# A change to a kernel

A Trainium2 kernel in raw Bass. Each change is traced through the code before it is run; then its result is given, and at the end why.

## The inputs

The reference program's inputs, by name, type and shape:

~~~text
x: float32 [64, 32, 128]
cond_1024: float32 [64, 128]
L0_cond_Wx: float32 [128, 128]
L0_cond_Wh: float32 [128, 128]
L0_cond_b: float32 [128]
L0_ffn_ws1: float32 [128, 128]
L0_ffn_bs1: float32 [128]
L0_ffn_ws2: float32 [128, 128]
L0_ffn_bs2: float32 [128]
L0_ffn_We1: float32 [31, 128, 128]
L0_ffn_Be1: float32 [31, 128]
L0_ffn_We2: float32 [31, 128, 128]
L0_ffn_Be2: float32 [31, 128]
L0_ffn_Wr: float32 [128, 31]
L0_ffn_br: float32 [31]
L1_cond_gate_w: float32 [384, 4]
L1_cond_gate_b: float32 [4]
L1_cond_time_w: float32 [128, 8]
L1_cond_time_b: float32 [8]
L1_cond_ew1: float32 [4, 128, 512]
L1_cond_eb1: float32 [4, 512]
L1_cond_ew2: float32 [4, 512, 128]
L1_cond_eb2: float32 [4, 128]
L1_cond_sw1: float32 [128, 512]
L1_cond_sb1: float32 [512]
L1_cond_sw2: float32 [512, 128]
L1_cond_sb2: float32 [128]
L1_ffn_gate_w: float32 [8, 128]
L1_ffn_w1: float32 [8, 128, 512]
L1_ffn_b1: float32 [8, 512]
L1_ffn_w2: float32 [8, 512, 128]
L1_ffn_b2: float32 [8, 128]
~~~

## The kernel

This version passes the check below. Parts that the changes do not touch are left out, as marked.

~~~python
from contextlib import ExitStack
import concourse.bass as bass
from concourse import mybir
ACT = mybir.ActivationFunctionType
ALU = mybir.AluOpType
AX = mybir.AxisListType.X
F32 = mybir.dt.float32
F32R = mybir.dt.float32r
BF16 = mybir.dt.bfloat16
I32 = mybir.dt.int32
U32 = mybir.dt.uint32
B, T, D = 64, 32, 128
NT = B * T
P = 128
TILES = NT // P
C0 = 512
J0 = NT // C0
C1 = 1024
E0, K0 = 31, 3
N0 = E0 + 1
EC, KC = 4, 2
NC_ = EC + 1
EF, KF = 8, 2
FC = 4
H = FC * P
GW = 32
T_HEAD = T_WRIST = T // 3
NEG = -3.0e38
TAKEN = 3.0e38
R_B0 = 0
R_BC = R_B0 + N0
R_BF = R_BC + NC_ * FC
R_YC = R_BF + EF * FC
R_GF = R_YC + NC_
ROWS = R_GF + EF
LAG0 = 5
N_SMALL = 14
Q1 = NT // C0
SEEN = {0: (0, NT), 1: (0, NT), 2: None, 3: (T_HEAD * B, NT), 4: (0, NT)}
def columns(e, q):
    a, b = q * C0, (q + 1) * C0
    if e == 2:
        lo, hi = T_HEAD * B, (T_HEAD + T_WRIST) * B
        spans = [(a, min(b, lo)), (max(a, hi), b)]
    else:
        lo, hi = SEEN[e]
        spans = [(max(a, lo), min(b, hi))]
    spans = [(s - a, t - a) for s, t in spans if s < t]
    assert len(spans) <= 1
    return spans[0] if spans else None
UNITS = [(0, q, 0, C0) for q in range(Q1)]
# ... lines 52 to 54 left out
NU = len(UNITS)
GROUPS = [(4 * q, 4, max(u for u in range(NU) if UNITS[u][1] == q)) for q in range(Q1 - 1)]
GROUPS += [(TILES - 4, 2, NU - 3), (TILES - 2, 2, NU - 1)]
NG = len(GROUPS)
ENDS = [g[2] for g in GROUPS]
LAG = 4
RING = 6
ITEMS = NU * FC
def cast_by_vector(u, f):
    return f == FC - 1 and u % 2 == 0
N_CAST = [sum(cast_by_vector(u, f) for u in range(n // FC + 1) for f in range(FC if u < n // FC else n % FC + 1))
          for n in range(ITEMS)]
def adds_upto(u):
    return sum(1 for a in ADDS if a <= u)
S1 = EF + 1
ROW = D + 1 + EF
TS = 256
STATIC = EF
DYN = NT * KF // TS - 1
NTAU = STATIC + DYN
RANKS = NT
N_PIECE = RANKS // P
AWAY = 1 << 20
XR = 16
KB = 1024
WR = 3
SPLIT1, SPLIT2 = 1, 8
def build(nc, x, cond, Wx, Wh, rb, ws1, bs1, ws2, bs2, We1, Be1, We2, Be2, Wr, br,
          cgw, cgb, ctw, ctb, ew1, eb1, ew2, eb2, sw1, sb1, sw2, sb2, fgw, fw1, fb1, fw2, fb2, out):
    ctx = ExitStack()
    with ctx:
        TOP = 207 * KB
        base = (nc.sbuf_base + 63) // 64 * 64
        ctx.enter_context(nc.sbuf_tensor("arena", [P, TOP // 4], F32))
        def at(name, offset, shape, dt):
            return nc.alloc_sbuf_tensor_at(name, shape, dt, offset=base + offset)
        free = [190 * KB + 896]
        def sb(name, shape, dt):
            size = 1
            for n in shape[1:]:
                size *= n
            size *= 2 if dt == BF16 else 4
            t = at(name, free[0], shape, dt)
            free[0] += (size + 31) // 32 * 32
            assert free[0] <= TOP, (name, free[0])
            return t
        def sem(name):
            return ctx.enter_context(nc.semaphore(name))
        x_f = at("x_f", 0, [P, NT], F32)
# ... lines 104 to 137 left out
        ysb = at("ysb", 82 * KB, [P, 3, 2, D], F32)
        bsb = at("bsb", 85 * KB, [P, 2, 2, D], F32)
# ... lines 140 to 142 left out
        empty9 = at("empty9", 176 * KB, [P, S1, ROW], F32)
# ... lines 144 to 159 left out
        wx = sb("wx", [D, D], F32)
# ... lines 161 to 224 left out
        g_f = sb("g_f", [P, 4, 2], F32)
        b1d = sb("b1d", [P, 2, FC], F32)
        ps = ctx.enter_context(nc.psum_tensor("ps", [P, 8, 512], F32))
        bank = lambda n: ps[:, n, :]
        gt_d = nc.dram_tensor("gt_d", (GW, NT), F32, kind="Internal").ap()
        disp = nc.dram_tensor("disp", (RANKS * S1, ROW), F32, kind="Internal").ap()
        out2 = nc.dram_tensor("out2_d", (NT, D), F32, kind="Internal").ap()
        disp_rs = disp.rearrange("(r s) c -> r s c", s=S1)
        disp_k = disp.rearrange("(k p s) c -> k p (s c)", p=P, s=S1)
# ... lines 234 to 248 left out
        s_fill = sem("s_fill")
# ... lines 250 to 264 left out
        s_away = sem("s_away")
# ... lines 266 to 348 left out
        s_g = sem("s_g")
        s_m2 = sem("s_m2")
        s_bs = sem("s_bs")
        s_yev = sem("s_yev")
# ... lines 353 to 358 left out
        def experts(eng, count, body):
            body(0, True, False)
            with eng.Fori(1, count - 1) as e:
                body(e, False, False)
            body(count - 1, False, True)
        def by_act(n):
            return n + 1 - N_CAST[n]
        def added(eng, t):
            eng.wait_ge(s_sa[t % 2], 32 * (t // 2 + 1))
        def xrow(t):
            return xrow_a[:, t, :, :] if t < XR else xrow_b[:, t - XR, :, :]
        def merge(eng, parts):
            added(eng, NTAU - 1)
            for k in parts:
                eng.dma_start(o1[:, 4 * k:4 * k + 4, :], out_p[:, 4 * k:4 * k + 4, :]).then_inc(s_o1[k], 16)
            for k in parts:
                eng.wait_ge(s_sum, k + 1)
                eng.dma_start(out_p[:, 4 * k:4 * k + 4, :], o1[:, 4 * k:4 * k + 4, :]).then_inc(s_fin, 16)
        def hid_at(t, f):
            return hid[:, 2 * (t % 2) + f // 2, TS * (f % 2):TS * (f % 2) + TS]
        def hid_pair(t, h):
            return hid[:, 2 * (t % 2) + h, :]
        def split_at(t, f, hi):
            if t % 3 == 2:
                return (hid2h if hi else hid2l)[:, f, :]
            return (hid_hi if hi else hid_lo)[:, 2 * (t % 3) + f // 2, TS * (f % 2):TS * (f % 2) + TS]
        def split_pair(t, h, hi):
            if t % 3 == 2:
                return (hid2h if hi else hid2l)[:, 2 * h:2 * h + 2, :].rearrange("p a b -> p (a b)")
            return (hid_hi if hi else hid_lo)[:, 2 * (t % 3) + h, :]
        @block.sync
        def _(sp):
            def quarter(q):
                for s in range(2):
                    sp.dma_start(nat[64 * s:64 * s + 64, 4 * q:4 * q + 4, :],
                                 x_v[s, :, 4 * q:4 * q + 4, :]).then_inc(s_x[q], 16)
# ... lines 395 to 439 left out
            def gates_of(i):
                for par in range(2):
                    sp.wait_ge(s_hg0, i * (2 * J0) + (par - 2) * J0)
                    sp.dma_start(G0[par][:], gt_d[bass.ds(i * 2 + (par - 1), 1), :].broadcast_to([P, NT])
                                 ).then_inc(s_g0[par], 16)
# ... lines 445 to 454 left out
            def wf_load(k):
                e, layer = k // 2, k % 2
                dst = rawf[:, k % WR, :]
                if layer == 0:
                    sp.dma_start(dst, fw1[e]).then_inc(s_wraw[k % WR], 16)
                else:
                    sp.dma_start(dst.rearrange("p (c f) -> p c f", f=P),
                                 fw2[e].rearrange("(c p) f -> p c f", p=P)).then_inc(s_wraw[k % WR], 16)
# ... lines 463 to 478 left out
            def load(t):
                rows_of = disp_rs[0:TS, t, :] if t < STATIC else disp[bass.ds(first_of[t - STATIC], TS, step=S1), :]
                sp.dma_start(xrow(t), rows_of.rearrange("(a p) c -> p a c", p=P)).then_inc(s_ld[t], 16)
            def weights(t):
                j = t - STATIC
                e = expert_of[j]
                if j >= 2:
                    sp.wait_ge(s_m1, 2 * (t - 2) + 2)
                    sp.wait_ge(s_rb, t - 1)
                else:
                    sp.wait_ge(s_wfl, 2 * EF)
                sp.dma_start(w1d[:, j % 2, :, :].bitcast(F32),
                             wf1[:, bass.ds(e, 1), :, :].rearrange("p o a b -> p (o a) b").bitcast(F32)
                             ).then_inc(s_w1d[j % 2], 16)
                sp.dma_start(b1d[:, j % 2, :], cols[:, bass.ds(e * FC + R_BF, FC)]).then_inc(s_w1d[j % 2], 16)
# ... lines 494 to 519 left out
        def _(pool):
            G = nc.gpsimd
# ... lines 522 to 529 left out
            def link(ins):
                made[0] += 1
                ins.then_inc(s_pk, 1)
                pool.wait_ge(s_pk, made[0])
# ... lines 534 to 544 left out
            def lo0(e, par, which):
                raw, hi, lo, s_hi, s_lo = ((raw1, w1h0, w1l0, s_w1hi0, s_w1lo0),
                                           (raw2, w2h0, w2l0, s_w2hi0, s_w2lo0))[which]
                pool.wait_ge(s_hi, e + 1)
                nc.gpsimd.tensor_tensor(lo[:, par, :], raw[:, bass.ds(e * D, D)], hi[:, par, :].bitcast(F32),
                                        ALU.subtract).then_inc(s_lo, 1)
# ... lines 551 to 559 left out
            for q in range(4):
                cut = slice(q * C0, (q + 1) * C0)
                pool.wait_ge(s_h, T)
                G.tensor_tensor(x_f[:, cut], x_f[:, cut], h_f[:, cut], ALU.add).then_inc(s_res, 1)
            lo0(1, 1, 1)
            for s in range(2):
# ... lines 566 to 568 left out
            def pair_lo0(i, more):
                lo0(i * 2, 0, 0)
                lo0(i * 2, 0, 1)
                lo0(i * 2 + 1, 1, 0)
                more(i)
                lo0(i * 2 + 1, 1, 1)
            def low_c1(i):
                e = bass.ds(i - SPLIT1, 1)
                pool.wait_ge(s_wch, i + (1 - SPLIT1))
                G.tensor_tensor(wc1[:, e, 1, :], rawc[:, e, :], wc1[:, e, 0, :].bitcast(F32),
                                ALU.subtract).then_inc(s_wcl, 1)
            def split_c2(i):
                e = bass.ds(i - SPLIT2, 1)
                G.tensor_copy(wc2[:, e, 0, :], rawc[:, e, :]).then_inc(s_wch, 1)
                pool.wait_ge(s_wch, i + (1 - SPLIT2 + NC_))
                G.tensor_tensor(wc2[:, e, 1, :], rawc[:, e, :], wc2[:, e, 0, :].bitcast(F32),
                                ALU.subtract).then_inc(s_wcl, 1)
# ... lines 586 to 593 left out
            pool.wait_ge(s_y0, 2 * J0)
            G.memset(empty9[:], 0.0).then_inc(s_rowz, 1)
            pool.wait_ge(s_rowz, 1)
            G.memset(empty9[:, :, D:D + 1].bitcast(I32), AWAY).then_inc(s_away, 1)
            with pool.Fori(SPLIT2 + NC_, N0 // 2) as i:
                pair_lo0(i, lambda i: None)
            def biases():
                pool.wait_ge(s_agg, 3)
                pool.wait_ge(s_xtp, Q1)
                G.memset(b2diag[:], 0.0).then_inc(s_b2z, 1)
            def scatter(g, i, k):
                G.indirect_dma_start(
                    out=disp, out_offset=bass.IndirectOffsetOnAxis(ap=idx[:, i, k:k + 1].bitcast(U32), axis=0),
                    in_=stage[:, i, :], in_offset=None, bounds_check=RANKS * S1 - 1, oob_is_err=False
                ).then_inc(s_disp, 16)
# ... lines 609 to 611 left out
            def send(most, ready):
                n = sent
                while n < len(to_send) and n < sent + most and to_send[n][0] < ready:
                    g, i, k = to_send[n]
                    if n == 0:
                        pool.wait_ge(s_fill, 16 * N_PIECE)
                    if n == 0 or to_send[n - 1][0] != g:
                        pool.wait_ge(s_idx, g + 1)
# ... lines 620 to 629 left out
            for t in range(NTAU):
                pool.wait_ge(s_yev, 2 * t + 2)
                if t == 0:
                    for k in range(2):
# ... lines 634 to 647 left out
        def _(act):
            A = nc.scalar
            act.dma_start(wx[:], Wx).then_inc(s_rnnw, 16)
            act.dma_start(rb_c[:], rb.unsqueeze(1)).then_inc(s_rnnw, 16)
            act.wait_ge(s_cond, 2)
            nc.scalar.activation(silu_e[:], cond2[:], ACT.Exp, scale=-1.0).then_inc(s_silue, 1)
            def route_exp(q, cut, n, shifts):
                act.wait_ge(s_shift, shifts)
                nc.scalar.activation(ex[:, cut, 0:n], g_r1[:, cut, 0:n], ACT.Exp).then_inc(s_ex, 1)
            def w_hi0(par, cut, which, first=False):
                raw, hi, s = ((raw1, w1h0, s_w1hi0), (raw2, w2h0, s_w2hi0))[which]
                act.wait_ge(s_w0, 64)
                if not first:
                    act.wait_ge(s_w0b, 32)
                nc.scalar.activation(hi[:, par, :], raw[:, cut], ACT.Copy).then_inc(s, 1)
            act.wait_ge(s_rnnw, 64)
            for t in range(T):
# ... lines 665 to 676 left out
            def item0(n, i, m, last):
# ... lines 678 to 684 left out
                if j == 0:
                    act.wait_ge(s_b0, e + 1)
                nc.scalar.activation(hid0[:, m % 4, :], bank(4 + m % 4), ACT.Gelu,
                                     bias=bias0_cur[:, e_par:e_par + 1]).then_inc(s_hid0, 1)
                if not (isinstance(n, int) and n == 0):
# ... lines 690 to 696 left out
            def hi0(n, m):
                if isinstance(n, int) and n < J0:
                    act.wait_ge(s_hid0, n + 1)
                    src = hid0
                else:
                    act.wait_ge(s_hg0, n - (J0 - 1))
                    src = yg0
                if not (isinstance(n, int) and n < 8):
                    act.wait_ge(s_y0, n - 7)
                nc.scalar.activation(hid_hi0[:, m % 8, :], src[:, m % 4, :], ACT.Copy).then_inc(s_hi0, 1)
            def pair0(i, first, last):
                for m in range(2 * J0):
                    item0(i * (2 * J0) + m, i, m, last)
            experts(act, N0 // 2, pair0)
            hi0(N_ITEMS0 - 1, 2 * J0 - 1)
            def x1_hi(q):
                cut = slice(q * C0, (q + 1) * C0)
                act.wait_ge(s_x1, q + 1)
                nc.scalar.activation(in_hi[:, cut], x_f[:, cut], ACT.Copy).then_inc(s_x1hi, 1)
            x1_hi(0)
            x1_hi(1)
            def tokens_out(g):
                i, n, _ = GROUPS[g]
                act.wait_ge(s_ctp, g + 1)
                A.activation(stage[:, i:i + n, 0:D], bank(3)[:, 0:n * D].rearrange("p (i d) -> p i d", d=D),
                             ACT.Copy).then_inc(s_ctk, 1)
            for u in range(NU):
                e, q, lo, hi = UNITS[u]
                for f in range(FC):
                    n = FC * u + f
                    src = bank(4 + n % 4)[:, lo:hi]
                    bias = cols[:, R_BC + e * FC + f:R_BC + e * FC + f + 1]
                    act.wait_ge(s_full, n + 1)
                    if n == 0:
                        act.wait_ge(s_cols, 1)
                    if n >= 4:
                        act.wait_ge(s_lo, n - 3)
                    A.activation(hid[:, n % 4, lo:hi], src, ACT.Gelu_apprx_tanh, bias=bias).then_inc(s_hid, 1)
                    if not cast_by_vector(u, f):
                        if n >= RING:
                            act.wait_ge(s_y, n - RING + 1)
                        A.activation(hid_hi[:, n % RING, lo:hi], src, ACT.Gelu_apprx_tanh,
                                     bias=bias).then_inc(s_hia, 1)
                    if n in (0, 1):
                        x1_hi(2 + n)
                    if 1 <= n <= N_PIECE:
                        if n == 1:
                            act.wait_ge(s_away, 1)
                        act.dma_start(disp_k[n - 1], empty9[:].rearrange("p s c -> p (s c)")).then_inc(s_fill, 16)
                    if n in (3, 6, 9, 12):
                        k = n // 3 - 1
                        act.wait_ge(s_xtp, k + 1)
                        if k >= 2:
                            act.wait_ge(s_base[k % 2], 32)
                        A.activation(xtok[:, k % 2, :, :], bank(3).rearrange("p (i d) -> p i d", d=D),
                                     ACT.Copy).then_inc(s_xte, 1)
                    if n == 10:
                        act.wait_ge(s_lac, 1)
                        A.activation(la[:], ps[:, 2, 0:EC], ACT.Copy).then_inc(s_la, 1)
                    if n == 11:
                        act.wait_ge(s_shc, 1)
                        A.activation(ex_c[:], sh_c[:], ACT.Exp).then_inc(s_exc, 1)
                    if n == 16:
                        act.wait_ge(s_gcp, 1)
                        A.activation(gc_T[:].rearrange("p e b -> p (e b)"), ps[:, 2, 64:64 + EC * B],
                                     ACT.Copy).then_inc(s_gcT, 1)
                    for g in range(NG - 1):
                        if n == FC * ENDS[g] + (12 if g < NG - 2 else 10):
# ... lines 765 to 767 left out
            A.activation(gat[:], stage[:, :, D + 1:ROW], ACT.Exp).then_inc(s_gexp, 1)
            for k in range(4):
                act.wait_ge(s_obp, k + 1)
                A.activation(obias[:, 4 * k:4 * k + 4, :].rearrange("p i d -> p (i d)"), bank(4 + k),
                             ACT.Copy).then_inc(s_ob, 1)
            def split_x(t):
                act.wait_ge(s_tr, t + 1)
                if t >= 3:
                    act.wait_ge(s_m1, 2 * (t - 3) + 2)
                A.activation(xs_hl[:, t % 3, 0, :], bank(t % 2)[:, 0:TS], ACT.Copy).then_inc(s_xhi, 1)
            def exps(t):
                if t >= 4:
                    act.wait_ge(s_g, t - 3)
                A.activation(exf[:, t % 4, :, :], xrow(t)[:, :, D + 1:ROW], ACT.Exp).then_inc(s_exf, 1)
            for t in range(2):
                split_x(t)
                exps(t)
            for t in range(NTAU + 2):
                if t < NTAU:
                    if t >= 2:
                        act.wait_ge(s_hl, t - 1)
                    for h in range(2):
                        act.wait_ge(s_m1, 2 * t + h + 1)
                        if t >= STATIC and h == 0:
                            act.wait_ge(s_w1d[(t - STATIC) % 2], 32 * ((t - STATIC) // 2 + 1))
                        for to_hi in range(1 + h):
                            if to_hi and t >= 3:
                                act.wait_ge(s_m2, 2 * (t - 3) + 2)
                            for f in (2 * h, 2 * h + 1):
                                if t < STATIC:
                                    bias = cols[:, R_BF + t * FC + f:R_BF + t * FC + f + 1]
                                else:
                                    bias = b1d[:, (t - STATIC) % 2, f:f + 1]
                                op = A.activation(split_at(t, f, True) if to_hi else hid_at(t, f),
                                                  bank(2 + 2 * (t % 2) + h)[:, TS * (f % 2):TS * (f % 2) + TS],
                                                  ACT.Relu, bias=bias)
                        op.then_inc((s_ra, s_rb)[h], 1)
                        if h == 0 and t + 2 < NTAU:
                            split_x(t + 2)
                            exps(t + 2)
                if t >= 2:
                    k = t - 2
                    act.wait_ge(s_g, k + 1)
                    for a in range(2):
                        act.wait_ge(s_m2, 2 * k + a + 1)
                        if k >= 2:
                            act.wait_ge(s_yev, 2 * (k - 2) + a + 1)
                        A.activation(bsb[:, k % 2, a, :], bank(6 + a)[:, P:2 * P], ACT.Copy,
                                     scale=g_f[:, k % 4, a:a + 1]).then_inc(s_bs, 1)
            merge(act, (1, 3))
        @block.vector
        def _(dve):
            chain = [0]
            def link(ins):
                chain[0] += 1
                ins.then_inc(s_v, 1)
                dve.wait_ge(s_v, chain[0])
            V = nc.vector
            dve.wait_ge(s_condp, 1)
            V.tensor_copy(cond2[:, 0, :], ps[:, 6, 0:B]).then_inc(s_cond, 1)
            for i in range(TILES):
                dve.wait_ge(s_xp, i + 1)
                V.tensor_copy(x_f[:, i * P:(i + 1) * P], ps[:, 4 + i % 2, 0:P]).then_inc(s_xt, 1)
                if i == 0:
                    V.tensor_copy(cond2[:, 1, :], ps[:, 6, 0:B]).then_inc(s_cond, 1)
            dve.wait_ge(s_silue, 1)
            link(V.tensor_scalar(silu_e[:], silu_e[:], 1.0, None, ALU.add))
            link(V.reciprocal(silu_e[:], silu_e[:]))
            V.tensor_tensor(silu2[:], cond2[:], silu_e[:], ALU.mult).then_inc(s_silu, 1)
            def biases_and_modulation():
                dve.wait_ge(s_rowp, 1)
                V.tensor_copy(cols[:], ps[:, 6, 128:128 + ROWS]).then_inc(s_cols, 1)
                dve.wait_ge(s_small, 16 * N_SMALL)
                dve.wait_ge(s_modp, 1)
                V.tensor_tensor(mod[:], ps[:, 6, 256:256 + 2 * EC], ctb_b[:], ALU.add).then_inc(s_mod, 1)
                dve.wait_ge(s_mod, 1)
                V.tensor_scalar(mod[:, 0:EC], mod[:, 0:EC], 1.0, None, ALU.add).then_inc(s_mod, 1)
# ... lines 845 to 862 left out
            def softmax(tiles, n, exs, out_g):
                cut = slice(tiles[0], tiles[-1] + 1)
                dve.wait_ge(s_ex, exs)
                link(V.tensor_reduce(ssum[:, cut], ex[:, cut, 0:n], AX, ALU.add))
                link(V.reciprocal(rsum[:, cut], ssum[:, cut]))
                link(V.tensor_tensor(ex[:, cut, 0:n], ex[:, cut, 0:n], taken[:, cut, 0:n], ALU.mult))
                V.tensor_tensor(out_g, ex[:, cut, 0:n],
                                rsum[:, cut].unsqueeze(2).broadcast_to([P, len(tiles), n]),
                                ALU.mult).then_inc(s_gates, 1)
            def gates_T_out(q):
                dve.wait_ge(s_gTp, 4 * q + 4)
                V.tensor_copy(gates_T[:, q * C0:(q + 1) * C0], ps[0:GW, 3, :]).then_inc(s_gT, 1)
            def route0(q, part):
                tiles = list(range(4 * q, 4 * q + 4))
                if part == 0:
                    dve.wait_ge(s_lgp, 4 * q + 4)
                    V.tensor_tensor(lg0[:, 4 * q:4 * q + 4, 0:E0],
                                    ps[:, 2, 128 * q:128 * q + 128].rearrange("p (i e) -> p i e", e=GW)[:, :, 0:E0],
                                    br_b[:].unsqueeze(1).broadcast_to([P, 4, E0]), ALU.add).then_inc(s_lg, 1)
                    dve.wait_ge(s_lg, q + 1)
                    topk(lg0, tiles, E0, K0, take8, 0, 0)
                    topk(lg0, tiles, E0, K0, take8, 1, E0 + 9)
                else:
                    softmax(tiles, E0, q + 1, gates[:, 4 * q:4 * q + 4, 0:E0])
            def bias0(e, par):
                V.tensor_scalar(bias0_cur[:, par:par + 1], cols[:, bass.ds(e + R_B0, 1)], 0.0, None,
                                ALU.add).then_inc(s_b0, 1)
# ... lines 890 to 910 left out
            def hg0(n, i, m):
                j = m % J0
                dve.wait_ge(s_hid0, n + 1)
                if isinstance(n, int) and n < 2 * J0:
                    dve.wait_ge(s_g1[j], 16)
                elif j == 0:
                    dve.wait_ge(s_g0[m // J0], i * 16 + (16 if m == 0 else 0))
                if not (isinstance(n, int) and n < J0 + 4):
                    dve.wait_ge(s_lo0, n - 3)
                V.tensor_tensor(yg0[:, m % 4, :], hid0[:, m % 4, :], G0[m // J0][:, j * C0:(j + 1) * C0],
                                ALU.mult).then_inc(s_hg0, 1)
            def lo0(n, m):
                dve.wait_ge(s_hi0, n + 1)
                src = hid0 if isinstance(n, int) and n < J0 else yg0
                V.tensor_tensor(hid_lo0[:, m % 8, :], src[:, m % 4, :], hid_hi0[:, m % 8, :].bitcast(F32),
                                ALU.subtract).then_inc(s_lo0, 1)
            def pair0(i, first, last):
                for m in range(2 * J0):
                    n = i * (2 * J0) + m
                    if not (first and m < J0):
                        hg0(n, i, m)
                    if not (first and m == 0):
                        lo0(n - 1, (m - 1) % 8)
                    if m % J0 == 0 and not (first and m == 0) and not (last and m == J0):
                        bias0(i * 2 + (m // J0 + 1), 1 - m // J0)
            gates_T_out(3)
            experts(dve, N0 // 2, pair0)
            def x1(q):
                cut = slice(q * C0, (q + 1) * C0)
                dve.wait_ge(s_res, q + 1)
                dve.wait_ge(s_y0, N_ITEMS0 - J0 + q + 1)
                V.tensor_tensor(x_f[:, cut], x_f[:, cut], bank(q), ALU.add).then_inc(s_x1, 1)
            def x1_lo(q):
                cut = slice(q * C0, (q + 1) * C0)
                dve.wait_ge(s_x1hi, q + 1)
                V.tensor_tensor(in_lo[:, cut], x_f[:, cut], in_hi[:, cut].bitcast(F32), ALU.subtract).then_inc(s_x1lo, 1)
            x1(0)
            lo0(N_ITEMS0 - 1, 2 * J0 - 1)
# ... lines 949 to 953 left out
            def means(part):
# ... lines 955 to 967 left out
                for k, count in enumerate((T, T - T_WRIST, T - T_HEAD)):
                    V.tensor_scalar(agg[:, k, :, :], agg_t[:, k, :].unsqueeze(1).broadcast_to([P, 2, B]),
                                    1.0 / count, None, ALU.mult).then_inc(s_agg, 1)
            def gate_c(part):
                if part == 0:
# ... lines 973 to 994 left out
            def cast(n, a, b):
                dve.wait_ge(s_hid, n + 1)
                if n >= RING:
                    dve.wait_ge(s_y, n - RING + 1)
                V.tensor_copy(hid_hi[:, n % RING, a:b], hid[:, n % 4, a:b]).then_inc(s_hiv, 1)
                dve.wait_ge(s_hiv, N_CAST[n])
            def lo(n, a, b):
                V.tensor_tensor(hid_lo[:, n % RING, a:b], hid[:, n % 4, a:b],
                                hid_hi[:, n % RING, a:b].bitcast(F32), ALU.subtract).then_inc(s_lo, 1)
            def evac(u):
# ... lines 1005 to 1007 left out
                if e == 0:
                    V.tensor_scalar(c_f[:, q * C0:(q + 1) * C0], bank(u % 2), bias, None, ALU.add).then_inc(s_ev, 1)
                    return
                if u == Q1:
                    dve.wait_ge(s_gcT, 1)
                V.scalar_tensor_tensor(yg[:, u % 2, a:b].rearrange("p (t b) -> p t b", b=B),
                                       bank(u % 2)[:, a:b].rearrange("p (t b) -> p t b", b=B), bias,
                                       gc_T[:, e - 1, :].unsqueeze(1).broadcast_to([P, (b - a) // B, B]),
                                       ALU.add, ALU.mult).then_inc(s_ev, 1)
            def own_add(u):
                _, q, a, b = UNITS[u]
                dve.wait_ge(s_ev, u + 1)
                add = V.tensor_tensor(c_f[:, q * C0 + a:q * C0 + b], c_f[:, q * C0 + a:q * C0 + b],
                                      yg[:, u % 2, a:b], ALU.add)
                if u in ENDS:
                    add.then_inc(s_c, 1)
                else:
                    link(add)
            def wf_split(k):
                e, layer = k // 2, k % 2
                raw = rawf[:, k % WR, :]
                hi, low = wf1[:, e, 0, :], wf1[:, e, 1, :]
                if layer == 1:
                    raw = raw.rearrange("p (c f) -> p c f", f=P)
                    hi, low = wf2[:, e, :, 0, :], wf2[:, e, :, 1, :]
                dve.wait_ge(s_wraw[k % WR], 16 * (k // WR + 1))
                if k == 2 * (EF - 2):
                    dve.wait_ge(s_fill, 16 * N_PIECE)
                link(V.tensor_copy(hi, raw))
                V.tensor_tensor(low, raw, hi.bitcast(F32), ALU.subtract).then_inc(s_wfl, 1)
# ... lines 1038 to 1055 left out
            def route1_places(g):
# ... lines 1057 to 1070 left out
                V.scalar_tensor_tensor(run9[:], ranks[:, nt, :], float(S1), run9[:],
                                       ALU.mult, ALU.add).then_inc(s_run, 1)
                dve.wait_ge(s_run, g + 1)
            def tables():
                link(V.tensor_tensor(t_cmp[:, :, 0:EF - 1], cnt[0:1, :].unsqueeze(2).broadcast_to([1, EF, EF - 1]),
                                     kk[0:1, :].unsqueeze(1).broadcast_to([1, EF, EF - 1]), ALU.is_gt))
                link(V.tensor_reduce(t_m[:], t_cmp[:, :, 0:EF - 1], AX, ALU.add))
                link(V.tensor_tensor(t_cmp[:], upto[0:1, :, :], t_m[:].unsqueeze(1).broadcast_to([1, EF, EF]),
                                     ALU.mult))
                link(V.tensor_reduce(t_end[:], t_cmp[:], AX, ALU.add))
                link(V.tensor_tensor(t_past[:], cf[0:1, 0:DYN].unsqueeze(2).broadcast_to([1, DYN, EF]),
                                     t_end[:].unsqueeze(1).broadcast_to([1, DYN, EF]), ALU.is_ge))
                link(V.tensor_reduce(t_e[:], t_past[:], AX, ALU.add))
                link(V.tensor_tensor(t_pm[:], t_past[:], t_m[:].unsqueeze(1).broadcast_to([1, DYN, EF]), ALU.mult))
                link(V.tensor_reduce(t_off[:], t_pm[:], AX, ALU.add))
                link(V.tensor_tensor(t_off[:], cf[0:1, 1:DYN + 1], t_off[:], ALU.subtract))
                link(V.tensor_scalar(t_off[:], t_off[:], float(RANKS // TS - 1), float(TS * S1), ALU.min, ALU.mult))
                V.tensor_tensor(tab[:, 0, 0:DYN], t_off[:], t_e[:], ALU.add).then_inc(s_tab, 1)
                V.tensor_scalar(tab[:, 1, 0:DYN], t_e[:], float(EF - 1), None, ALU.min).then_inc(s_tab, 1)
            def gates_of_tokens():
                dve.wait_ge(s_gexp, 1)
                link(V.tensor_reduce(gsum[:], gat[:], AX, ALU.add))
                link(V.reciprocal(grec[:], gsum[:]))
                link(V.tensor_tensor(gat[:], gat[:], taken_f[:], ALU.mult))
                V.tensor_tensor(gat[:], gat[:], grec[:].unsqueeze(2).broadcast_to([P, TILES, EF]),
                                ALU.mult).then_inc(s_gat, 1)
                dve.wait_ge(s_gatp, 1)
                V.tensor_copy(gatT[:], ps[:, 2, 128:256]).then_inc(s_gatT, 1)
            EARLY = 10
            for u in range(NU):
# ... lines 1101 to 1140 left out
            def split_x(t):
                dve.wait_ge(s_xhi, t + 1)
                V.tensor_tensor(xs_hl[:, t % 3, 1, :], bank(t % 2)[:, 0:TS], xs_hl[:, t % 3, 0, :].bitcast(F32),
                                ALU.subtract).then_inc(s_xlo, 1)
            def gate_f(t):
                dve.wait_ge(s_exf, t + 1)
                if t >= STATIC:
                    j = t - STATIC
                    e = bass.ds(expert_of[j], 1)
                else:
                    e = slice(t, t + 1)
                link(V.tensor_reduce(ssum_f[:], exf[:, t % 4, :, :], AX, ALU.add))
                link(V.reciprocal(rsum_f[:], ssum_f[:]))
                if t >= 4:
                    dve.wait_ge(s_yev, 2 * (t - 4) + 2)
                V.tensor_tensor(g_f[:, t % 4, :].unsqueeze(2), exf[:, t % 4, :, e], rsum_f[:].unsqueeze(2),
                                ALU.mult).then_inc(s_g, 1)
            for t in range(2):
                split_x(t)
            for t in range(NTAU + 2):
                if t < NTAU:
                    for h in range(2):
                        if h == 0:
                            dve.wait_ge(s_ra, t + 1)
                            if t >= 3:
                                dve.wait_ge(s_m2, 2 * (t - 3) + 2)
                            V.tensor_copy(split_pair(t, 0, True), hid_pair(t, 0)).then_inc(s_v, 1)
                            chain[0] += 1
                            dve.wait_ge(s_v, chain[0])
                        else:
                            dve.wait_ge(s_rb, t + 1)
                        op = V.tensor_tensor(split_pair(t, h, False), hid_pair(t, h),
                                             split_pair(t, h, True).bitcast(F32), ALU.subtract)
                        if h == 0:
                            if t + 2 < NTAU:
                                split_x(t + 2)
                            gate_f(t)
                    op.then_inc(s_hl, 1)
                if t >= 2:
                    k = t - 2
                    for a in range(2):
                        dve.wait_ge(s_bs, 2 * k + a + 1)
                        if k >= 3 and a == 0:
                            added(dve, k - 3)
                        V.scalar_tensor_tensor(ysb[:, k % 3, a, :], bank(6 + a)[:, 0:P], g_f[:, k % 4, a:a + 1],
                                               bsb[:, k % 2, a, :], ALU.mult, ALU.add).then_inc(s_yev, 1)
            dve.wait_ge(s_o2, 16)
            for k in range(4):
                dve.wait_ge(s_o1[k], 16)
                V.tensor_tensor(o1[:, 4 * k:4 * k + 4, :], o1[:, 4 * k:4 * k + 4, :], o2[:, 4 * k:4 * k + 4, :],
                                ALU.add).then_inc(s_sum, 1)
        @block.tensor
        def _(pe):
            M = nc.tensor
            def mm3(o, wts, src, start=True, stop=True):
                (wa, wb), (va, vb) = wts, src
                M.matmul(o, wa, va, start=start, stop=False, skip_group_check=True)
                M.matmul(o, wa, vb, start=False, stop=False, skip_group_check=True)
                return M.matmul(o, wb, va, start=False, stop=stop, skip_group_check=True)
            def x_tile(i):
                if i % 4 == 0:
                    pe.wait_ge(s_x[i // 4], 32)
                if i >= 2:
                    pe.wait_ge(s_xt, i - 1)
                M.transpose(ps[:, 4 + i % 2, 0:P], nat[:, i, :], ident[:]).then_inc(s_xp, 1)
            pe.wait_ge(s_id, 1)
            for _ in range(9):
                M.matmul(ps[:, 7, 0:P], ident[:], ident[:], start=True, stop=True)
            pe.wait_ge(s_rnnw, 64)
            M.transpose(ps[:, 6, 0:B], cond_n[:], ident[0:B, 0:B]).then_inc(s_condp, 1)
            x_tile(0)
            x_tile(1)
            def x_part(t):
                if t % 2 == 0:
                    pe.wait_ge(s_xt, t // 2 + 1)
                M.matmul(ps[:, t % 2, 0:B], wx[:], x_f[:, t * B:(t + 1) * B], start=True, stop=False)
            def logits(q, k):
                if k == 0:
                    if q:
                        pe.wait_ge(s_lg, q)
                    else:
                        pe.wait_ge(s_rt, 32)
                i = 4 * q + k
                M.matmul(ps[:, 2, i * GW:i * GW + E0], h_f[:, i * P:(i + 1) * P], wr[:],
                         start=True, stop=True).then_inc(s_lgp, 1)
            def gates_turn(q, k):
                if k == 0:
                    pe.wait_ge(s_gates, q + 1)
                    if q:
                        pe.wait_ge(s_gT, q)
                M.transpose(ps[0:GW, 3, k * P:(k + 1) * P], gates[:, 4 * q + k, :], ident[:]).then_inc(s_gTp, 1)
            between = {t: [] for t in range(T + 1)}
            for k in range(3):
                between[28 + 2 * k - k // 2].append((logits, 3, k))
            for i in range(2, TILES):
                between[i // 2].append((x_tile, i))
            for k in range(4):
                for q in range(3):
                    between[8 * q + 8 + k].append((logits, q, k))
                    between[min(T, 8 * q + (16 if k == 0 else 19 + k))].append((gates_turn, q, k))
            x_part(0)
            for t in range(T):
                if t == 0:
                    pe.wait_ge(s_cond, 1)
                    prev = cond2[:, 0, :]
                else:
                    pe.wait_ge(s_h, t)
                    prev = h_f[:, (t - 1) * B:t * B]
                M.matmul(ps[:, t % 2, 0:B], wh[:], prev, start=False, stop=True).then_inc(s_step, 1)
                if t + 1 < T:
                    x_part(t + 1)
                    M.matmul(ps[:, 7, 0:P], wx[:], x_f[:, 0:P], start=True, stop=True)
                for work in between[t]:
                    work[0](*work[1:])
                if t == 18:
                    pe.wait_ge(s_small, 16 * N_SMALL)
                    M.transpose(ps[:, 6, 128:128 + ROWS], rows[:], ident[0:ROWS, 0:ROWS]).then_inc(s_rowp, 1)
                if t == 19:
                    pe.wait_ge(s_silu, 1)
                    M.matmul(ps[:, 6, 256:256 + 2 * EC], silu2[:].rearrange("p a b -> p (a b)"), ctw_s[:],
                             start=True, stop=True).then_inc(s_modp, 1)
            pe.wait_ge(s_h, T)
            logits(3, 3)
            for work in between[T]:
                work[0](*work[1:])
            def item0(n, i, m, first):
                e_par, j = m // J0, m % J0
                cut = slice(j * C0, (j + 1) * C0)
                e = i * 2 + e_par
                if j == 0:
# ... lines 1271 to 1275 left out
                if not (first and m < 4):
                    pe.wait_ge(s_hid0, n - 3)
                mm3(bank(4 + m % 4), (w1h0[:, e_par, :], w1l0[:, e_par, :]),
                    (in_hi[:, cut], in_lo[:, cut])).then_inc(s_z0, 1)
                if first and m == 2:
                    for k in range(4):
                        gates_turn(3, k)
            def second0(n, m, e, first, last):
                e_par, j = m // J0, m % J0
                if j == 0:
                    pe.wait_ge(s_w2lo0, e + 1)
                pe.wait_ge(s_lo0, n + 1)
                mm3(bank(j), (w2h0[:, e_par, :], w2l0[:, e_par, :]),
                    (hid_hi0[:, m % 8, :], hid_lo0[:, m % 8, :]),
                    start=False, stop=last and e_par == 1).then_inc(s_y0, 1)
            def open0(j):
                pe.wait_ge(s_gT, 4 if j == 3 else j + 1)
                if j == 2:
                    pe.wait_ge(s_lg, 4)
                M.matmul(bank(j), be2[:], gates_T[:, j * C0:(j + 1) * C0], start=True, stop=False,
                         skip_group_check=True)
            def pair0(i, first, last):
                for m in range(2 * J0):
                    item0(i * (2 * J0) + m, i, m, first)
                    if first and m in (1, 3, 5):
                        for j in {1: (0, 1), 3: (2,), 5: (3,)}[m]:
                            open0(j)
                    if not (first and m < LAG0):
                        b = m - LAG0
                        second0(i * (2 * J0) + b, b % (2 * J0), i * 2 + b // J0, first and b >= 0, last and b >= 0)
            experts(pe, N0 // 2, pair0)
            for n in range(N_ITEMS0 - LAG0, N_ITEMS0):
                second0(n, n % (2 * J0), n // J0, False, True)
            def second(n):
                u, f = n // FC, n % FC
                e, q, a, b = UNITS[u]
                if f == 0:
                    if u >= 2:
                        pe.wait_ge(s_ev, u - 1)
                    pe.wait_ge(s_wcl, 2 * NC_)
                pe.wait_ge(s_lo, n + 1)
                mm3(bank(u % 2)[:, a:b], (wc2[:, e, 0, f * P:(f + 1) * P], wc2[:, e, 1, f * P:(f + 1) * P]),
                    (hid_hi[:, n % RING, a:b], hid_lo[:, n % RING, a:b]), start=f == 0, stop=f == FC - 1
                    ).then_inc(s_y, 1)
            def residual_out(q):
                if q:
                    pe.wait_ge(s_xte, q)
                pe.wait_ge(s_x1, max(4, q + 1))
                for i in range(4):
                    op = M.transpose(bank(3)[:, i * P:(i + 1) * P],
                                     x_f[:, (4 * q + i) * P:(4 * q + i + 1) * P], ident[:])
                op.then_inc(s_xtp, 1)
# ... lines 1328 to 1399 left out
            pe.wait_ge(s_gat, 1)
            M.transpose(ps[:, 2, 128:256], gat[:].rearrange("p i e -> p (i e)"), ident[:]).then_inc(s_gatp, 1)
            pe.wait_ge(s_b2, 16 * TILES)
            pe.wait_ge(s_gatT, 1)
            for k in range(4):
                M.matmul(bank(4 + k), gatT[:], b2diag[:, 4 * k:4 * k + 4, :].rearrange("p i d -> p (i d)"),
                         start=True, stop=True).then_inc(s_obp, 1)
            def turn(t):
                pe.wait_ge(s_ld[t], 16)
                if t >= 2:
                    pe.wait_ge(s_xlo, t - 1)
                for a in range(2):
                    op = M.transpose(bank(t % 2)[:, a * P:(a + 1) * P], xrow(t)[:, a, 0:D], ident[:])
                op.then_inc(s_tr, 1)
            def first(t):
                pe.wait_ge(s_xlo, t + 1)
                if t < STATIC:
                    pe.wait_ge(s_wfl, 2 * t + 1)
                else:
                    pe.wait_ge(s_w1d[(t - STATIC) % 2], 32 * ((t - STATIC) // 2 + 1))
                for h in range(2):
                    if t >= 2:
                        pe.wait_ge((s_ra, s_rb)[h], t - 1)
                    for f in (2 * h, 2 * h + 1):
                        wts = wf1[:, t, :, :] if t < STATIC else w1d[:, (t - STATIC) % 2, :, :]
                        op = mm3(bank(2 + 2 * (t % 2) + h)[:, TS * (f % 2):TS * (f % 2) + TS],
                                 (wts[:, 0, f * P:(f + 1) * P], wts[:, 1, f * P:(f + 1) * P]),
                                 (xs_hl[:, t % 3, 0, :], xs_hl[:, t % 3, 1, :]))
                    op.then_inc(s_m1, 1)
            def out_of(t):
                if t >= STATIC:
                    j = t - STATIC
                    e = bass.ds(expert_of[j], 1)
                else:
                    e = slice(t, t + 1)
                pe.wait_ge(s_wfl, 2 * min(t, STATIC - 1) + 2)
                pe.wait_ge(s_hl, t + 1)
                for a in range(2):
                    if t >= 1:
                        pe.wait_ge(s_yev, 2 * (t - 1) + a + 1)
                    o = bank(6 + a)
                    for f in range(FC):
                        s = slice(a * P, (a + 1) * P)
                        w = wf2[:, e, f, :, :].rearrange("p o a b -> p (o a b)")
                        M.matmul(o[:, 0:2 * P], split_at(t, f, True)[:, s], w, start=f == 0, stop=False,
                                 skip_group_check=True)
                        op = M.matmul(o[:, 0:P], split_at(t, f, False)[:, s], w[:, 0:P], start=False,
                                      stop=f == FC - 1, skip_group_check=True)
                    op.then_inc(s_m2, 1)
            pe.wait_ge(s_ob, 4)
            pe.wait_ge(s_tab, 2)
            _, expert_of = nc.values_load_multi_w_load_instructions(
                tab[0:1, 1, 0:DYN], engines=[mybir.EngineType.PE], min_val=0, max_val=EF - 1,
                skip_runtime_bounds_check_because="tables() holds every value below its limit")
            for t in range(2):
                turn(t)
            for t in range(NTAU + 2):
                if t < NTAU:
                    first(t)
                if t + 2 < NTAU:
                    turn(t + 2)
                if t >= 2:
                    out_of(t - 2)
_INS = ['x', 'cond_1024', 'L0_cond_Wx', 'L0_cond_Wh', 'L0_cond_b', 'L0_ffn_ws1', 'L0_ffn_bs1', 'L0_ffn_ws2',
        'L0_ffn_bs2', 'L0_ffn_We1', 'L0_ffn_Be1', 'L0_ffn_We2', 'L0_ffn_Be2', 'L0_ffn_Wr', 'L0_ffn_br',
        'L1_cond_gate_w', 'L1_cond_gate_b', 'L1_cond_time_w', 'L1_cond_time_b', 'L1_cond_ew1', 'L1_cond_eb1',
        'L1_cond_ew2', 'L1_cond_eb2', 'L1_cond_sw1', 'L1_cond_sb1', 'L1_cond_sw2', 'L1_cond_sb2',
        'L1_ffn_gate_w', 'L1_ffn_w1', 'L1_ffn_b1', 'L1_ffn_w2', 'L1_ffn_b2']
def kernel(**inputs):
    import numpy as _np
    import concourse.bacc as _bacc
    from concourse import mybir as _mybir
    from concourse.bass_utils import run_bass_kernel_spmd as _run
    nc = _bacc.Bacc("TRN2", target_bir_lowering=False, num_devices=1)
    arrays, args = {}, []
    for name in _INS:
        a = _np.ascontiguousarray(inputs[name])
        arrays[f"in_{name}_dram"] = a
        args.append(nc.dram_tensor(f"in_{name}_dram", a.shape, _mybir.dt.from_np(a.dtype), kind="ExternalInput").ap())
    args.append(nc.dram_tensor("out_0_dram", (B, T, D), F32, kind="ExternalOutput").ap())
    build(nc, *args)
# ... lines 1481 to 1483 left out
~~~

## The check

Each version is built for the chip and then run in the instruction-level simulator with its race detector on. The run must end, and the outputs must be finite and agree with the reference within bounds. A version can fail by a data race, a semaphore race, a deadlock, NaN or inf, wrong values, a read of memory that it has not written, or a refusal by the build. The simulator fills memory that was never written with NaN and refuses most reads of bytes that still belong to an earlier tile.

## Change 1, to the kernel above

~~~diff
--- before.py
+++ after.py
@@ -742,7 +742,7 @@
                     if 1 <= n <= N_PIECE:
                         if n == 1:
                             act.wait_ge(s_away, 1)
-                        act.dma_start(disp_k[n - 1], empty9[:].rearrange("p s c -> p (s c)")).then_inc(s_fill, 16)
+                        act.dma_start(disp_k[0], empty9[:].rearrange("p s c -> p (s c)")).then_inc(s_fill, 16)
                     if n in (3, 6, 9, 12):
                         k = n // 3 - 1
                         act.wait_ge(s_xtp, k + 1)
~~~

### Trace

1. The diff has one hunk, in the scalar engine's unit loop. The destination of the fill DMA changes from `disp_k[n - 1]` to `disp_k[0]`. Source `empty9`, the increment `s_fill` by 16, the wait on `s_away`, and the number of DMAs stay. The touched memory is the DRAM tensor `disp`.

2. Sizes. NT = 2048 and P = 128, so RANKS = 2048 and N_PIECE = 16. S1 = 9 and ROW = 128 + 1 + 8 = 137. `disp` has 18432 rows of 137 floats. `disp_k` views it as k = 16, p = 128, 1233 floats, so one piece is 128 × 4932 = 631296 bytes and covers ranks 128k to 128k + 127 with all nine slots. Source `empty9` flattens to [128, 1233], and `disp_k[0]` has the same shape as any other piece. The operand is legal.

3. Does the semaphore count still hold? `if 1 <= n <= N_PIECE` fires for n = 1 to 16, giving 16 DMAs of 16 each, total 256. The waits `pool.wait_ge(s_fill, 16 * N_PIECE)` and, on the vector engine, `dve.wait_ge(s_fill, 16 * N_PIECE)` ask for 256. Both are met only by all sixteen DMAs, so no hang arises and no partial count is used.

4. Is the source ready? `empty9` is zeroed on the pool engine, `s_rowz` is waited on, then the AWAY column is written with `s_away`. The scalar queue waits `s_away` at n == 1, before the first DMA. That part closes; sixteen reads of one source do no harm to each other.

5. What do the destinations look like over the trips? Before, n = 1 wrote piece 0, n = 2 piece 1, n = 16 piece 15: disjoint ranges. After, n = 1, n = 2, n = 9 and n = 16 all write bytes 0 to 631295 of `disp`.

6. Does anything order the write at n = 2 after the write at n = 1? Between them the scalar engine runs the rest of item 1 (`x1_hi(3)`) and the start of item 2: `act.wait_ge(s_full, n + 1)`, the Gelu activations with `s_hid` and `s_hia`, then the next `act.dma_start`. Printed waits on that path name `s_full`, `s_lo`, `s_y`, `s_x1`, `s_xtp`, `s_base` and similar compute or other-load semaphores. None is `s_fill`. The two printed consumers of `s_fill` ask for 256, which needs the last fill too, so they cannot order an earlier fill before a later one.

7. Could the shared issuing queue order them? The Trainium skill's DMA page says two DMAs through the same engine and queue are not ordered in their writes: a later descriptor may finish while an earlier one is still writing, and only the full completion semaphore gives the order. So the sixteen writes overlap in address with no happens-before edge. Their data is identical, yet they remain unordered accesses to the same DRAM bytes. The pair n = 1, n = 2 is the first such pair.

8. What of ranks 128 to 2047? Nothing printed besides the fill and `scatter` writes `disp`. `scatter` writes only rows that a token is sent to. `load(t)` reads 256 ranks of a slot: for t < STATIC `disp_rs[0:TS, t, :]`, whose ranks 128 to 255 are no longer filled, and for dynamic tiles `disp[bass.ds(first_of[...], TS, step=S1), :]`, starting at a multiple of 256 ranks.

9. Are those always covered by tokens? With KF = 2 there are 4096 rows over 8 experts, while NTAU = 23 tiles hold 5888 rows. So at least 1792 loaded rows hold no token unless tiles repeat rows through the clamp `RANKS // TS - 1`. Slot 8, which `t_e` = 8 selects for spare tiles, is an empty slot as well. `load(t)` would then read never-written DRAM rows, including the index column that had held AWAY. The bodies of `send` and `route1_places` are partly left out, so exact rows are not derived here.

10. The order of the two faults: the fills run during the C1 units, n = 1 to 16. The loads of `disp` come after the scatters, which wait for 256 on `s_fill`. The unordered overlapping writes are met well before any unwritten row is read.

11. Forecast: the overlapping unordered fill writes to `disp_k[0]` exist on every schedule and come first, so a data race in DRAM is expected. The unwritten rows, read later, would be the next failure if the race were not reported.

Verdict before the run: it fails with a data race (chance of passing: 3 in 100).

### Result

The version failed with a data race.

~~~text
RaceCondition: Single-core race (core 0)
WRITE(disp) without proper synchronization with prior op WRITE(disp) that updates s_fill to 16, but this WRITE only waited on s_fill >= 0. Both are SDMA packets (numbered per (queue, engine) ring, over the whole run, in the order their producers registered them): prior is packets on HWDGE queue of Activation (qActDynamicHW) engines 0,1,2,3,4,5,6,7,8,9,10,11,12,13,14,15 (#2 on engine 0); current is packets on HWDGE queue of Activation (qActDynamicHW) engines 0,1,2,3,4,5,6,7,8,9,10,11,12,13,14,15 (#3 on engine 0): same ring (engine 0), but no packet from #2 up to (not including) #3 carries DMB o [cut]
Prior Instruction I-1702 : ACT DMACopy wait:S[s_away]>=1 out=[dt.float32@disp_set:[[1233, 128], [1, 1233]]] in=[dt.float32@empty9_89_set:[[1233, 128], [1, 1233]]] queue=qActDynamicHW mode=Copy oob_is_err=True cce_op=AluOpType.bypass single_packet=False ant_dge_precooked=True  update:S[s_fill]+=16
Current Instruction I-1706 : ACT DMACopy out=[dt.float32@disp_set:[[1233, 128], [1, 1233]]] in=[dt.float32@empty9_89_set:[[1233, 128], [1, 1233]]] queue=qActDynamicHW mode=Copy oob_is_err=True cce_op=AluOpType.bypass single_packet=False ant_dge_precooked=True  update:S[s_fill]+=16
~~~

## Why change 1 failed

Another version passed the same check. Against the failing version (the hunks that bear on the fault; 6 others are left out):

~~~diff
--- before.py
+++ after.py
@@ -742,7 +742,7 @@
                     if 1 <= n <= N_PIECE:
                         if n == 1:
                             act.wait_ge(s_away, 1)
-                        act.dma_start(disp_k[0], empty9[:].rearrange("p s c -> p (s c)")).then_inc(s_fill, 16)
+                        act.dma_start(disp_k[n - 1], empty9[:].rearrange("p s c -> p (s c)")).then_inc(s_fill, 16)
                     if n in (3, 6, 9, 12):
                         k = n // 3 - 1
                         act.wait_ge(s_xtp, k + 1)
~~~

The fault is the destination `disp_k[0]`. For n = 1 to 16 the scalar engine issues `act.dma_start(disp_k[0], ...)`, so sixteen DMAs write the same 128 × 1233 floats of `disp`. The message names the first two: I-1702, which carries `wait:S[s_away]>=1`, and I-1706, which "only waited on s_fill >= 0". No wait on `s_fill` stands between them. The printed waits on it, `pool.wait_ge(s_fill, 16 * N_PIECE)` and `dve.wait_ge(s_fill, 16 * N_PIECE)`, ask for 256, so they need the last fill.

The deciding rule is in the Trainium skill's DMA page and in the message: sharing a queue or ring does not order the completion of writes; the full completion semaphore does. In the passing kernel the same unordered DMAs were protected by `disp_k[n - 1]`, which gives each its own 128 ranks.

The repair's printed hunk restores that index and cures the fault, because the destinations no longer overlap.

On a chip the overlapping writes themselves carry identical bytes from `empty9`, so their order alone changes nothing. The edit also leaves ranks 128 to 2047 unfilled while `load(t)` reads ranks 128 to 255 in its static tiles. Rows there that no token reaches would keep old DRAM content, including the column that should hold AWAY. That harm is likely, not run.

The trace in hindsight. Steps 6 and 7 decided it: no wait on `s_fill` between fills, and one queue does not order writes. The result confirms that pair, n = 1 and n = 2, and the order given in step 10. Step 6 is false in a detail: the code runs `x1_hi(3)` before the fill of n = 1, not between the two fills, and of the waits it lists only `s_full` is taken between them, since the others belong to n of 3 or more or to `x1_hi`. Its conclusion, that no wait on `s_fill` lies there, stands. The counts recompute: 18432 rows, 631296 bytes, 256, 23 tiles, 5888 against 4096. The second fault, unwritten rows, rests partly on the left-out `send` and `route1_places`; the run stopped before it, and the passing version, which fills all sixteen pieces, does not have it.

To carry over. When an edit makes the destination index of a DMA in a loop constant, check whether a completion wait separates successive writes, and which parts of the tensor are then left unwritten before they are read.
